# Attention stage: index row, score column and softmax weights moved from SBUF into the spare PSUM bank

A Trainium2 kernel in raw Bass, reviewed for correctness before it was run.

## The reference

~~~python
import numpy as np
import jax
import jax.numpy as jnp
def _softmax(x, axis=-1):
    return jax.nn.softmax(x, axis=axis)
def _gelu(x):
    return jax.nn.gelu(x, approximate=True)
def _silu(x):
    return jax.nn.silu(x)
def _sigmoid(x):
    return jax.nn.sigmoid(x)
def _layernorm(x, axis=-1, eps=1e-05):
    m = jnp.mean(x, axis=axis, keepdims=True)
    v = jnp.var(x, axis=axis, keepdims=True)
    return (x - m) / jnp.sqrt(v + eps)
def _scatter_add(tgt, idx, src, axis=0):
    return tgt.at[idx].add(src)
def _segment_sum(src, seg, n):
    return jax.ops.segment_sum(src, seg, n)
kernel_name = 'mk_gnn_resnorm_d4_gnn_r32_61b624'
def setup_inputs(seed: int=0):
    np.random.seed(seed)
    _w = jnp.asarray
    def _rec_inputs():
        import jax
        import jax.numpy as jnp
        _gk = jax.random.key(seed)
        x = -0.000202 + 1 * jax.random.normal(jax.random.fold_in(_gk, 1), (3125, 64), jnp.float32)
        src = jax.random.randint(jax.random.fold_in(_gk, 2), (100000,), 0, 3125, jnp.int32)
        dst = jax.random.randint(jax.random.fold_in(_gk, 3), (100000,), 0, 3125, jnp.int32)
        _o = jnp.argsort(dst, stable=True)
        src = src[_o]
        dst = dst[_o]
        edge_attr_64 = 0.000189758 + 1.00013 * jax.random.normal(jax.random.fold_in(_gk, 13), (100000, 64), jnp.float32)
        edge_type_8 = jax.random.randint(jax.random.fold_in(_gk, 15), (100000,), 0, 8, jnp.int32)
        return (x, src, dst, edge_attr_64, edge_type_8)
    x, src, dst, edge_attr_64, edge_type_8 = _rec_inputs()
    def _L0_gnn_setup():
        import jax, jax.numpy as jnp
        import numpy as np
        NEG_SLOPE = 0.2
        def _gat_relation(x, src, dst, mask, N, Wr, a_src, a_dst, br):
            h = x @ Wr
            s = h @ a_src
            d = h @ a_dst
            e = jax.nn.leaky_relu(s[src] + d[dst], negative_slope=NEG_SLOPE)
            e = jnp.where(mask, e, -jnp.inf)
            m = jax.ops.segment_max(e, dst, num_segments=N)
            w = jnp.where(mask, jnp.exp(e - m[dst]), 0.0)
            denom = jax.ops.segment_sum(w, dst, num_segments=N)
            alpha = w / denom[dst]
            msg = alpha[:, None] * h[src]
            return jax.ops.segment_sum(msg, dst, num_segments=N) + br
        key = jax.random.key(seed)
        ks = jax.random.split(key, 9)
        N, E, D, F, R = (3125, 50000, 64, 64, 8)
        x = jax.random.normal(ks[0], (N, D), dtype=jnp.float32)
        edge_index = jax.random.randint(ks[1], (2, E), 0, N, dtype=jnp.int32)
        edge_type = jax.random.randint(ks[2], (E,), 0, R, dtype=jnp.int32)
        W_self = jax.random.normal(ks[3], (D, F), dtype=jnp.float32) * 0.1
        b_self = jax.random.normal(ks[4], (F,), dtype=jnp.float32) * 0.1
        W = jax.random.normal(ks[5], (R, D, F), dtype=jnp.float32) * 0.1
        att_src = jax.random.normal(ks[6], (R, F), dtype=jnp.float32) * 0.1
        att_dst = jax.random.normal(ks[7], (R, F), dtype=jnp.float32) * 0.1
        bias = jax.random.normal(ks[8], (R, F), dtype=jnp.float32) * 0.1
        return {'x': x, 'edge_index': edge_index, 'edge_type': edge_type, 'W_self': W_self, 'b_self': b_self, 'W': W, 'att_src': att_src, 'att_dst': att_dst, 'bias': bias}
    _L0_gnn_all = _L0_gnn_setup()
    _L0_gnn_in = {k: v for k, v in _L0_gnn_all.items() if k in ('W_self', 'b_self', 'W', 'att_src', 'att_dst', 'bias')}
    del _L0_gnn_all
    def _L1_gnn_setup():
        import jax, jax.numpy as jnp
        import numpy as np
        N_NODES = 3125
        N_EDGES = 50000
        D_IN = 64
        D_OUT = 64
        key = jax.random.key(seed)
        k1, k2, k3, k4, k5 = jax.random.split(key, 5)
        feat = jax.random.normal(k1, (N_NODES, D_IN), dtype=jnp.float32)
        weight1 = jax.random.normal(k2, (D_IN, D_OUT), dtype=jnp.float32) * (1.0 / np.sqrt(D_IN))
        weight2 = jax.random.normal(k3, (D_IN, D_OUT), dtype=jnp.float32) * (1.0 / np.sqrt(D_IN))
        src = jax.random.randint(k4, (N_EDGES,), 0, N_NODES, dtype=jnp.int32)
        dst = jax.random.randint(k5, (N_EDGES,), 0, N_NODES, dtype=jnp.int32)
        return {'feat': feat, 'weight1': weight1, 'weight2': weight2, 'src': src, 'dst': dst}
    _L1_gnn_all = _L1_gnn_setup()
    _L1_gnn_in = {k: v for k, v in _L1_gnn_all.items() if k in ('weight1', 'weight2')}
    del _L1_gnn_all
    def _L2_gnn_setup():
        import jax, jax.numpy as jnp
        import numpy as np
        N_NODES = 50000
        N_EDGES = 25000
        D = 64
        N_LAYERS = 3
        key = jax.random.key(seed)
        ks = jax.random.split(key, 5)
        x = jax.random.normal(ks[0], (N_NODES, D), dtype=jnp.float32)
        edge_index = jax.random.randint(ks[1], (2, N_EDGES), 0, N_NODES, dtype=jnp.int64)
        scale = 1.0 / np.sqrt(D)
        W_msg = jax.random.normal(ks[2], (N_LAYERS, D, D), dtype=jnp.float32) * scale
        W_self = jax.random.normal(ks[3], (N_LAYERS, D, D), dtype=jnp.float32) * scale
        b = jax.random.normal(ks[4], (N_LAYERS, D), dtype=jnp.float32) * 0.01
        return {'x': x, 'edge_index': edge_index, 'W_msg': W_msg, 'W_self': W_self, 'b': b}
    _L2_gnn_all = _L2_gnn_setup()
    _L2_gnn_in = {k: v for k, v in _L2_gnn_all.items() if k in ('W_msg', 'W_self', 'b')}
    del _L2_gnn_all
    def _L3_gnn_setup():
        import jax, jax.numpy as jnp
        import numpy as np
        N_NODES = 50000
        N_EDGES = 25000
        D_NODE = 64
        D_EDGE = 64
        D_H = 128
        D_U = 32
        D_OUT = 64
        N_GRAPHS = 16
        key = jax.random.key(seed)
        ks = jax.random.split(key, 16)
        x = jax.random.normal(ks[0], (N_NODES, D_NODE), dtype=jnp.float32)
        edge_index = jax.random.randint(ks[1], (2, N_EDGES), 0, N_NODES, dtype=jnp.int64)
        edge_attr = jax.random.normal(ks[2], (N_EDGES, D_EDGE), dtype=jnp.float32)
        u = jax.random.normal(ks[3], (N_GRAPHS, D_U), dtype=jnp.float32)
        batch = jnp.sort(jax.random.randint(ks[4], (N_NODES,), 0, N_GRAPHS, dtype=jnp.int64))
        s = 0.05
        W1 = jax.random.normal(ks[5], (D_H, D_NODE + D_EDGE), dtype=jnp.float32) * s
        b1 = jax.random.normal(ks[6], (D_H,), dtype=jnp.float32) * s
        W2 = jax.random.normal(ks[7], (D_H, D_H), dtype=jnp.float32) * s
        b2 = jax.random.normal(ks[8], (D_H,), dtype=jnp.float32) * s
        Wa = jax.random.normal(ks[9], (D_H, D_NODE + D_H + D_U), dtype=jnp.float32) * s
        ba = jax.random.normal(ks[10], (D_H,), dtype=jnp.float32) * s
        Wb = jax.random.normal(ks[11], (D_OUT, D_H), dtype=jnp.float32) * s
        bb = jax.random.normal(ks[12], (D_OUT,), dtype=jnp.float32) * s
        return {'x': x, 'edge_index': edge_index, 'edge_attr': edge_attr, 'u': u, 'batch': batch, 'W1': W1, 'b1': b1, 'W2': W2, 'b2': b2, 'Wa': Wa, 'ba': ba, 'Wb': Wb, 'bb': bb}
    _L3_gnn_all = _L3_gnn_setup()
    _L3_gnn_in = {k: v for k, v in _L3_gnn_all.items() if k in ('u', 'W1', 'b1', 'W2', 'b2', 'Wa', 'ba', 'Wb', 'bb')}
    del _L3_gnn_all
    return {'x': x, 'src': src, 'dst': dst, 'edge_attr_64': edge_attr_64, 'edge_type_8': edge_type_8, 'L0_gnn_W_self': _L0_gnn_in['W_self'], 'L0_gnn_b_self': _L0_gnn_in['b_self'], 'L0_gnn_W': _L0_gnn_in['W'], 'L0_gnn_att_src': _L0_gnn_in['att_src'], 'L0_gnn_att_dst': _L0_gnn_in['att_dst'], 'L0_gnn_bias': _L0_gnn_in['bias'], 'L1_gnn_weight1': _L1_gnn_in['weight1'], 'L1_gnn_weight2': _L1_gnn_in['weight2'], 'L2_gnn_W_msg': _L2_gnn_in['W_msg'], 'L2_gnn_W_self': _L2_gnn_in['W_self'], 'L2_gnn_b': _L2_gnn_in['b'], 'L3_gnn_u': _L3_gnn_in['u'], 'L3_gnn_W1': _L3_gnn_in['W1'], 'L3_gnn_b1': _L3_gnn_in['b1'], 'L3_gnn_W2': _L3_gnn_in['W2'], 'L3_gnn_b2': _L3_gnn_in['b2'], 'L3_gnn_Wa': _L3_gnn_in['Wa'], 'L3_gnn_ba': _L3_gnn_in['ba'], 'L3_gnn_Wb': _L3_gnn_in['Wb'], 'L3_gnn_bb': _L3_gnn_in['bb']}
def reference(x, src, dst, edge_attr_64, edge_type_8, L0_gnn_W_self, L0_gnn_b_self, L0_gnn_W, L0_gnn_att_src, L0_gnn_att_dst, L0_gnn_bias, L1_gnn_weight1, L1_gnn_weight2, L2_gnn_W_msg, L2_gnn_W_self, L2_gnn_b, L3_gnn_u, L3_gnn_W1, L3_gnn_b1, L3_gnn_W2, L3_gnn_b2, L3_gnn_Wa, L3_gnn_ba, L3_gnn_Wb, L3_gnn_bb):
    import jax
    import jax.numpy as jnp
    def _L0_gnn_ref(x, edge_index, edge_type, W_self, b_self, W, att_src, att_dst, bias):
        import jax, jax.numpy as jnp
        import numpy as np
        NEG_SLOPE = 0.2
        def _gat_relation(x, src, dst, mask, N, Wr, a_src, a_dst, br):
            h = x @ Wr
            s = h @ a_src
            d = h @ a_dst
            e = jax.nn.leaky_relu(s[src] + d[dst], negative_slope=NEG_SLOPE)
            e = jnp.where(mask, e, -jnp.inf)
            m = jax.ops.segment_max(e, dst, num_segments=N)
            w = jnp.where(mask, jnp.exp(e - m[dst]), 0.0)
            denom = jax.ops.segment_sum(w, dst, num_segments=N)
            alpha = w / denom[dst]
            msg = alpha[:, None] * h[src]
            return jax.ops.segment_sum(msg, dst, num_segments=N) + br
        N = x.shape[0]
        R = W.shape[0]
        loops = jnp.arange(N, dtype=edge_index.dtype)
        src = jnp.concatenate([edge_index[0], loops])
        dst = jnp.concatenate([edge_index[1], loops])
        ones_loops = jnp.ones((N,), dtype=bool)
        out = x @ W_self + b_self
        for r in range(R):
            mask = jnp.concatenate([edge_type == r, ones_loops])
            out = out + _gat_relation(x, src, dst, mask, N, W[r], att_src[r], att_dst[r], bias[r])
        return out
    def _L1_gnn_ref(feat, weight1, weight2, src, dst):
        import jax, jax.numpy as jnp
        import numpy as np
        N_NODES = 3125
        N_EDGES = 50000
        D_IN = 64
        D_OUT = 64
        N = feat.shape[0]
        ones_e = jnp.ones(src.shape[0], dtype=feat.dtype)
        out_deg = jnp.clip(jax.ops.segment_sum(ones_e, src, num_segments=N), 1.0)
        feat_n = feat * jax.lax.rsqrt(out_deg)[:, None]
        h_src = feat_n[src]
        copy_sum = jax.ops.segment_sum(h_src, dst, num_segments=N)
        inner_sum = jax.ops.segment_sum(h_src * feat_n[dst], dst, num_segments=N)
        rst = copy_sum @ weight1 + inner_sum @ weight2
        in_deg = jnp.clip(jax.ops.segment_sum(ones_e, dst, num_segments=N), 1.0)
        rst = rst * jax.lax.rsqrt(in_deg)[:, None]
        return rst
    def _L2_gnn_ref(x, edge_index, W_msg, W_self, b):
        import jax, jax.numpy as jnp
        import numpy as np
        N_NODES = 50000
        N_EDGES = 25000
        D = 64
        N_LAYERS = 3
        n = x.shape[0]
        src, dst = (edge_index[0], edge_index[1])
        n_layers = W_msg.shape[0]
        for i in range(n_layers):
            msg = x[src] @ W_msg[i]
            agg = jax.ops.segment_sum(msg, dst, num_segments=n)
            x = x @ W_self[i] + agg + b[i]
            if i < n_layers - 1:
                x = jax.nn.relu(x)
        return x
    def _L3_gnn_ref(x, edge_index, edge_attr, u, batch, W1, b1, W2, b2, Wa, ba, Wb, bb):
        import jax, jax.numpy as jnp
        import numpy as np
        N_NODES = 50000
        N_EDGES = 25000
        D_NODE = 64
        D_EDGE = 64
        D_H = 128
        D_U = 32
        D_OUT = 64
        N_GRAPHS = 16
        row, col = (edge_index[0], edge_index[1])
        h = jnp.concatenate([x[col], edge_attr], axis=1)
        h = jax.nn.relu(h @ W1.T + b1)
        h = jax.nn.relu(h @ W2.T + b2)
        n = x.shape[0]
        summed = jax.ops.segment_sum(h, row, num_segments=n)
        cnt = jax.ops.segment_sum(jnp.ones((h.shape[0],), dtype=h.dtype), row, num_segments=n)
        agg = summed / jnp.maximum(cnt, 1.0)[:, None]
        z = jnp.concatenate([x, agg, u[batch]], axis=1)
        z = jax.nn.relu(z @ Wa.T + ba)
        return z @ Wb.T + bb
    edge_index = jnp.stack([src, dst])
    batch0 = jnp.zeros((3125,), jnp.int32)
    x = _layernorm(x + _L0_gnn_ref(x, edge_index, edge_type_8, L0_gnn_W_self, L0_gnn_b_self, L0_gnn_W, L0_gnn_att_src, L0_gnn_att_dst, L0_gnn_bias), axis=-1)
    x = _layernorm(x + _L1_gnn_ref(x, L1_gnn_weight1, L1_gnn_weight2, src, dst), axis=-1)
    x = _layernorm(x + _L2_gnn_ref(x, edge_index, L2_gnn_W_msg, L2_gnn_W_self, L2_gnn_b), axis=-1)
    x = _layernorm(x + _L3_gnn_ref(x, edge_index, edge_attr_64, L3_gnn_u, batch0, L3_gnn_W1, L3_gnn_b1, L3_gnn_W2, L3_gnn_b2, L3_gnn_Wa, L3_gnn_ba, L3_gnn_Wb, L3_gnn_bb), axis=-1)
    return x
_drawn_inputs = setup_inputs
def setup_inputs(seed=0):
    import zlib
    import numpy as np
    out = dict(_drawn_inputs(seed))
    spreads = {}
    factors = {'edge_attr_64': 8.0,
     'L0_gnn_att_dst': 19.931,
     'L2_gnn_b': 45.351,
     'L3_gnn_b1': 8.0,
     'L3_gnn_W2': 3.07,
     'L3_gnn_b2': 8.0,
     'L3_gnn_ba': 2.878}
    for name, (base, spread) in spreads.items():
        noise = np.random.default_rng([zlib.crc32(name.encode()), seed]).standard_normal(out[name].shape)
        drawn = base * np.exp(spread * noise) if base else spread * noise
        out[name] = jnp.asarray(drawn.astype(out[name].dtype))
    for name, factor in factors.items():
        out[name] = (out[name] * factor).astype(out[name].dtype)
    return out
~~~

## The kernel before

This version passed the check below.

Parts that the change does not touch are left out, as marked.

~~~python
from contextlib import ExitStack
import concourse.bass as bass
from concourse import mybir
from concourse.alu_op_type import AluOpType as ALU
ACT = mybir.ActivationFunctionType
AX = mybir.AxisListType.X
F32 = mybir.dt.float32
BF16 = mybir.dt.bfloat16
F16 = mybir.dt.float16
I32 = mybir.dt.int32
U32 = mybir.dt.uint32
P = 128
N = 3125
E = 100000
D = 64
R = 8
H = 128
DU = 32
NT = -(-N // P)
NP = NT * P
PAD_NODE = -(-N // 16) * 16
EC = -(-E // P)
EP = EC * P
GN = P // R
NG = PAD_NODE // GN + 1
GW = 208
B = 8
NB0 = -(-((E + (NG - 1) * (P - 1)) // P + -(-(EP - E) // P)) // (2 * B)) * 2
NB3 = -(-(EC + NT + 1) // (2 * B)) * 2
NV = P * B
CR = (EP + P) // (17 * P) * P
MW = 7
RW = MW + D
TW = D + 2
UNIT = 4 * P
Q2 = (EP + NT * (UNIT - 1)) // UNIT
HR = 144
JUNK = Q2 * UNIT
RECS = 3
EB = 6
TABLE_LAP = 9
EARLY = (NB3 // EB - TABLE_LAP - 2) * 2 * EB
LAP = 15
LATE = -(-(Q2 - EARLY) // LAP) * LAP
LOADS = 6
BIG = float(2.0 ** 100)
SLOPE = 0.2
EPS = 1e-5
CW = 512
DC = -(-NP // CW)
RING = 6
LONG = 4 * RING
AW = NT * GN
SW = AW + NT
SLOTS = NB0 * B + 1
PG = NP // GN
CG = CW // GN
HELD = 4
WHOLE = (NB0 - RING) // LONG
AHEAD = 1
FIRST_TILES = 12
LEAD = 3
# ... lines 63 to 65 left out
assert NB0 * B <= NV and NB3 * B <= NV and NG < GW
assert RING + LONG * WHOLE + 4 <= NB0 and 2 * P * B <= 2048 and NB0 <= P
class Steps:
    def __init__(self, eng, sem):
# ... lines 70 to 75 left out
class Stage(ExitStack):
# ... lines 77 to 83 left out
    def semaphore(self, name):
        self.sems.append(self.nc.alloc_semaphore(name=name))
        return self.sems[-1]
def edge_keys(nc, k):
    with Stage(nc) as c:
        def sb(name, shape, dt=F32):
            return c.enter_context(nc.sbuf_tensor(name, shape, dt))
        def sem(name):
            return c.semaphore(name)
# ... lines 93 to 111 left out
        hist = c.enter_context(nc.psum_tensor("hist", [P, P], F32))
        folded = c.enter_context(nc.psum_tensor("folded", [P, 512], F32))
# ... lines 114 to 119 left out
        CONSTANTS = 7
# ... lines 121 to 142 left out
        rows = sb("rows", [P, 4, R, TW])
        score = sb("score", [P, NT, 2, R])
        h_ps = c.enter_context(nc.psum_tensor("h_ps", [P, 2, CW], F32))
        s_ps = c.enter_context(nc.psum_tensor("s_ps", [P, 2, CW], F32))
        w_ps = c.enter_context(nc.psum_tensor("w_ps", [P, CW], F32))
# ... lines 148 to 178 left out
        def _(pool):
            step = Steps(pool, const_step)
            nc.gpsimd.iota(k.iota_row[:], [[1, P]], base=0, channel_multiplier=0,
                           allow_small_or_imprecise_dtypes=True)
            nc.gpsimd.iota(k.visit_col[:], [[1, B]], base=0, channel_multiplier=B,
                           allow_small_or_imprecise_dtypes=True)
            nc.gpsimd.iota(k.iota_low[:], [[1, P]], base=0, channel_multiplier=0,
                           allow_small_or_imprecise_dtypes=True)
            nc.gpsimd.iota(k.iota_wide[:], [[1, AW]], base=0, channel_multiplier=0,
# ... lines 188 to 233 left out
        def _(dve):
# ... lines 235 to 248 left out
            v.tensor_tensor(high_hot[:], high[:].unsqueeze(2).to_broadcast([P, 784, 16]),
                            k.iota_row[:, 0:16].unsqueeze(1).to_broadcast([P, 784, 16]),
                            ALU.is_equal).then_inc(hot_ready, 1)
            v.tensor_tensor(low_hot[:], low[:].unsqueeze(2).to_broadcast([P, 784, 16]),
                            k.iota_row[:, 0:16].unsqueeze(1).to_broadcast([P, 784, 16]),
                            ALU.is_equal).then_inc(hot_ready, 1)
            v.tensor_copy(src_f[:], src_i[:]).then_inc(key_step, 1)
            v.tensor_copy(dst_f[:], dst_i[:]).then_inc(key_step, 1)
# ... lines 257 to 301 left out
            for i, (counts, w) in enumerate(((cnt, GW), (cnt3, GW // 8))):
# ... lines 303 to 321 left out
                if i == 0:
                    step(v.tensor_scalar(scrap[:], ends[:], 0.0, float(SLOTS), ALU.is_equal, ALU.mult))
                    step(v.scalar_tensor_tensor(scrap[:], ends[:], -1.0, scrap[:], ALU.add, ALU.add))
                    step(v.tensor_copy(k.final_row[:, 8:8 + GW], scrap[0:1, :]))
# ... lines 326 to 346 left out
        def _(act):
# ... lines 348 to 350 left out
            for t in range(NT):
# ... lines 352 to 355 left out
                nc.scalar.copy(rows[:, t % 4, :, D + 1:TW], s_ps[:, t % 2, 0:R].unsqueeze(2)).then_inc(row_ready, 1)
                nc.scalar.copy(score[:, t], s_ps[:, t % 2, 0:2 * R].rearrange("p (w r) -> p w r", w=2)).then_inc(row_ready, 1)
                act.wait_ge(row_ready, 3 * t + 3)
                act.dma_start(k.table[t * P * R:(t + 1) * P * R, :].rearrange("(p r) f -> p (r f)", r=R),
                              rows[:, t % 4].rearrange("p r f -> p (r f)")).then_inc(row_written[t % 4], 16)
            for w in range(2):
                act.dma_start(k.score_row[w].rearrange("(t p r) -> p t r", p=P, r=R),
                              score[:, :, w, :]).then_inc(score_written, 16)
            act.wait_ge(score_written, 32)
            for i in range(4):
# ... lines 366 to 398 left out
def node_tables(nc, k):
    with Stage(nc) as c:
        def sb(name, shape, dt=F32):
            return c.enter_context(nc.sbuf_tensor(name, shape, dt))
        def sem(name):
            return c.semaphore(name)
# ... lines 405 to 413 left out
        v_ps = c.enter_context(nc.psum_tensor("v_ps", [P, 4, CW], F32))
        self_ps = c.enter_context(nc.psum_tensor("self_ps", [P, 4, CW], F32))
# ... lines 416 to 446 left out
        def _(dve):
# ... lines 448 to 457 left out
            for a in range(2):
                step(v.tensor_scalar(visit_hot[:, a, :], group_b[0:100, :], hundred[0:100, a:a + 1], None, ALU.is_equal))
            fresh = k.fresh[:, :, 0]
            v.memset(k.fresh[:, :, 1:2], 0.0).then_inc(fresh_ready, 1)
            step(v.tensor_tensor(fresh, group_b[:], prev_b[:], ALU.not_equal))
            step(v.tensor_scalar(fresh, fresh, -BIG, None, ALU.mult))
            step(v.tensor_copy(k.group_v[:], group_b[:]))
            dve.wait_ge(self_ready, 1)
# ... lines 466 to 480 left out
def group_records(nc, k):
    with Stage(nc) as c:
        def sb(name, shape, dt=F32):
            return c.enter_context(nc.sbuf_tensor(f"gr_{name}", shape, dt))
        def sem(name):
            return c.semaphore(f"gr_{name}")
# ... lines 487 to 496 left out
        before = c.enter_context(nc.psum_tensor("gr_before", [P, CW], F32))
        column = c.enter_context(nc.psum_tensor("gr_column", [P, CW], F32))
# ... lines 499 to 552 left out
        def _(dve):
# ... lines 554 to 556 left out
            def body(j, first):
                ch.wait()
                v.tensor_tensor(hot[:], k.group_f[:, bass.ds(j, 1)].to_broadcast([P, GW]), iota_group[:],
                                ALU.is_equal).then_inc(hot_ready, 1)
                dve.wait_ge(counted, j + 1)
                ch.step(v.tensor_tensor(places[:], before[:, 0:GW], next_place[:], ALU.add))
# ... lines 563 to 590 left out
class Turn:
    def __init__(self, o, it=None):
        self.o, self.it = o, it
    def __call__(self, per, more=0):
        return self.o * per + more if self.it is None else self.it * (LONG * per) + (self.o * per + more)
    def round(self, d):
        r = (self.o + d) // RING
        return r if self.it is None else self.it * (LONG // RING) + r
    def pairs(self, d):
        r = (self.o + d) // 2
        return r if self.it is None else self.it * (LONG // 2) + r
    def has(self, d):
        return self.it is not None or 0 <= self.o + d < NB0
    def after(self, d):
        return self.o >= d
def turns(eng, first, step):
    for o in range(first, RING):
        step(Turn(o))
    with eng.Fori(0, WHOLE) as it:
        for o in range(LONG):
            step(Turn(RING + o, it))
    for o in range(RING + LONG * WHOLE, NB0 + 2):
        step(Turn(o))
def attention(nc, k):
    with Stage(nc) as c:
        def sb(name, shape, dt=F32):
            return c.enter_context(nc.sbuf_tensor(f"at_{name}", shape, dt))
        def ps(name, shape, dt=F32):
            return c.enter_context(nc.psum_tensor(name, shape, dt))
        def sem(name):
            return c.semaphore(f"at_{name}")
        rec = sb("rec_s", [P, RING, B, MW])
        hs = sb("hs", [P, RING, B, TW])
        key = sb("key", [P, 2, 2, B])
        miss = sb("miss", [P, 2, B, P])
        far = sb("far", [P, 2, B, P])
        low_hot = sb("src_low_hot", [P, 2, B, P], F16)
        pair_hot = sb("pair_hot", [P, 2, B, SW], F16)
        count = sb("count_s", [P, 2, B + 1, SW], F16)
        hit = sb("hit", [P, 2, B, P])
        hit_t = sb("hit_t", [P, 2, B, P], BF16)
        run = sb("run", [P, 2, B, 2])
        lrelu = sb("lrelu", [P, 2, B, 2])
        best_rest = sb("best_rest", [P, 2, B])
        pick = sb("pick", [P, 2, 6, B], BF16)
        drawn = sb("drawn", [P, 2, B, 2])
        fade_in = sb("fade_in", [P, 2, B])
        fade = sb("fade", [P, 3, B])
        zed = sb("zed", [P, 2, B])
        lz = sb("lz", [P, 2, B])
        weight = sb("weight", [P, 2, B])
        hw = sb("hw", [P, 2, B, TW])
        masked = ps("masked", [P, B, P])
        picked = ps("picked", [P, CW])
        sums = ps("sums_ps", [P, 2, CW])
        near = ps("near_ps", [P, 2, CW])
        rec_loaded = [sem(f"rec_loaded{s}") for s in range(RING)]
        gathered = [sem(f"gathered{s}") for s in range(RING)]
        best_step, zed_step, key_step = sem("best_step"), sem("zed_step"), sem("key_step")
        parts_step = sem("parts_step")
        hot_ready, far_ready, masked_ready, top_ready = (sem("hot_ready"), sem("far_ready"), sem("masked_ready"),
                                                            sem("top_ready"))
        hit_ready, hit_t_ready, fade_asked, fade_ready = (sem("hit_ready"), sem("hit_t_ready"), sem("fade_asked"),
                                                          sem("fade_ready"))
        pick_ready, picked_ready, zed_taken, weight_asked = (sem("pick_ready"), sem("picked_ready"), sem("zed_taken"),
                                                             sem("weight_asked"))
        weight_ready, hw_ready, sums_ready, acc_step = (sem("weight_ready"), sem("hw_ready"), sem("sums_ready"),
                                                        sem("acc_step"))
        near_ready, count_ready, count_written = (sem("near_ready"), sem("count_ready"),
                                                  [sem("count_written0"), sem("count_written1")])
        deg_added, dst_copied = sem("deg_added"), sem("dst_copied")
        iota_ready, run_start, passed = sem("iota_ready"), sem("run_start"), sem("passed")
        acc_loaded, rec_written = sem("acc_loaded"), sem("records_written")
        iota_high = sb("iota_high", [P, NT])
        block = c.enter_context(nc.Block())
        A_LOOP = LONG // RING
        PARTS = WHOLE * A_LOOP
        @block.sync
        def _(sp):
            def load(n, d):
                s = (n.o + d) % RING
                _, offs = nc.values_load_multi_w_load_instructions(
                    k.att_row[0:1, 0, bass.ds(n(B, d * B), B)], engines=[mybir.EngineType.SP],
                    min_val=0, max_val=EP, skip_runtime_bounds_check_because="clamped to the table's end")
                if n.after(RING - d):
                    sp.wait_ge(gathered[s], n.round(d) * (16 * B))
                    sp.sem_inc(passed, 1)
                    sp.wait_ge(hot_ready, n(1, d + 1 - RING))
                for u in range(B):
                    sp.dma_start(rec[:, s, u, :], k.meta[bass.ds(offs[u], P), :]).then_inc(rec_loaded[s], 16)
# ... lines 681 to 687 left out
            def step(n):
                if n.has(4):
                    load(n, 4)
                if n.it is not None and n.o % RING == 0:
                    records(n.it * A_LOOP + (n.o // RING - 1), CR)
            for o in range(4):
                load(Turn(o), 0)
# ... lines 695 to 701 left out
        def _(pool):
            def step(n):
                if not n.has(0):
                    return
                s = n.o % RING
                pool.wait_ge(rec_loaded[s], (n.round(0) + 1) * (16 * B))
                if n.after(RING):
                    pool.wait_ge(hw_ready, n(1, 1 - RING))
                pool.sem_inc(passed, 1)
                for u in range(B):
                    if n.after(LEAD):
                        pool.wait_ge(near_ready, n(B, u + 1 - LEAD * B))
                        pool.sem_inc(passed, 1)
                    pool.indirect_dma_start(hs[:, s, u, :], None, k.table,
                                            bass.IndirectOffsetOnAxis(rec[:, s, u, 0:1].bitcast(U32), 0)
                                            ).then_inc(gathered[s], 16)
            nc.gpsimd.iota(iota_high[:], [[1, NT]], base=0, channel_multiplier=0,
                           allow_small_or_imprecise_dtypes=True).then_inc(iota_ready, 1)
            turns(pool, 0, step)
        @block.scalar
        def _(act):
            a = nc.scalar
            def turned(n, d, h):
# ... lines 725 to 730 left out
                a.activation(hit_t[:, s, half], masked[:, half], ACT.Identity, bias=k.ones_f[:, 0:1],
                             scale=1.0 / BIG).then_inc(hit_t_ready, 1)
            def hits(n, h):
                s, half = n.o % 2, slice(4 * h, 4 * h + 4)
                if h == 0:
                    act.wait_ge(far_ready, n(1, 1))
                    if n.after(2):
                        act.wait_ge(sums_ready, n(1, -1))
                a.activation(hit[:, s, half], far[:, s, half], ACT.Identity, bias=k.ones_f[:, 0:1],
                             scale=1.0 / BIG).then_inc(hit_ready, 1)
            def keep(n, d, i):
                if i == 0 and n.after(2 - d):
# ... lines 743 to 749 left out
            def step(n):
                if n.has(1):
                    keep(n, 1, 0)
                    keep(n, 1, 1)
                if n.has(-1):
                    act.wait_ge(weight_asked, n(1))
                    a.activation(weight[:, (n.o + 1) % 2], lz[:, (n.o + 1) % 2], ACT.Exp).then_inc(weight_ready, 1)
                if n.has(1):
                    keep(n, 1, 2)
                if n.has(0):
                    hits(n, 0)
                if n.has(1):
                    keep(n, 1, 3)
                if n.has(0):
                    act.wait_ge(fade_asked, n(1, 1))
                    a.activation(fade[:, n.o % 3], fade_in[:, n.o % 2], ACT.Exp).then_inc(fade_ready, 1)
                if n.has(1):
                    keep(n, 1, 4)
                if n.has(0):
                    hits(n, 1)
                if n.has(1):
                    keep(n, 1, 5)
                    turned(n, 1, 0)
# ... lines 773 to 778 left out
        def _(pe):
            def scores(n, d, h):
# ... lines 781 to 784 left out
                for u in range(4 * h, 4 * h + 4):
                    t = pe.transpose(masked[:, u, :], far[:, (n.o + d) % 2, u, :], k.ident[:])
                t.then_inc(masked_ready, 1)
            def picks(n, h):
# ... lines 789 to 832 left out
            def step(n):
                if n.has(1):
                    carries(n, 1)
                    pe.wait_ge(hot_ready, n(1, 2))
                    counts(n, 1, 0)
                if n.has(-2):
                    gather_sums(n, -2, 0)
                if n.has(1):
                    counts(n, 1, 1)
                if n.has(-2):
                    gather_sums(n, -2, 1)
                if n.has(1):
                    counts(n, 1, 2)
                    scores(n, 1, 0)
                    counts(n, 1, 3)
                    scores(n, 1, 1)
                    counts(n, 1, 4)
                if n.has(0):
                    picks(n, 0)
                if n.has(1):
                    counts(n, 1, 5)
                if n.has(0):
                    picks(n, 1)
                if n.has(1):
                    counts(n, 1, 6)
                    counts(n, 1, 7)
            turns(pe, -1, step)
        @block.vector
        def _(dve):
            v = nc.vector
            def pairs(n, d, u):
                return v.tensor_scalar(pair_hot[:, (n.o + d) % 2, u, 0:AW], k.iota_wide[:],
                                       rec[:, (n.o + d) % RING, u, 1:2], None, ALU.is_equal)
            def update(groups, n, d, u):
                a = k.acc[:, bass.ds(groups[u], 1), :].rearrange("p g f -> p (g f)")
                if n.after(1 - d) or u:
                    dve.wait_ge(acc_step, n(B, d * B + u))
                v.scalar_tensor_tensor(a, a, fade[:, (n.o + d) % 3, u:u + 1],
                                       sums[:, u // 4, (u % 4) * TW:(u % 4 + 1) * TW], ALU.mult, ALU.add
                                       ).then_inc(acc_step, 1)
            def step(n):
                here, back, next2, past = n.has(0), n.has(-1), n.has(2), n.has(-2)
                s, w = n.o % 2, (n.o + 1) % 2
                vis = bass.ds(n(B), B) if here else None
                if here:
                    dve.wait_ge(masked_ready, n(2, 2))
                    dve.wait_ge(hit_t_ready, n(2, 2))
                    v.tensor_reduce(k.self_top[:, vis, 1], masked[:], AX, ALU.max).then_inc(top_ready, 1)
                if n.has(1):
                    q = (n.o + 1) % RING
                    dve.wait_ge(gathered[q], (n.round(1) + 1) * (16 * B))
                    dve.wait_ge(key_step, n(2, 4))
                    if n.after(1):
                        dve.wait_ge(hit_ready, n(2))
                    v.scalar_tensor_tensor(far[:, w], miss[:, w], -BIG, hs[:, q, :, D + 1:D + 2].to_broadcast([P, B, P]),
                                           ALU.mult, ALU.add).then_inc(far_ready, 1)
                if back:
                    dve.wait_ge(picked_ready, n(1))
                    v.tensor_reduce(drawn[:, w], picked[:, 0:6 * B].rearrange("p (u w i) -> p u w i", w=2, i=3), AX,
                                    ALU.add).then_inc(zed_taken, 1)
                if here:
                    dve.wait_ge(top_ready, n(1, 1))
                    v.tensor_tensor_scan(run[:, s].rearrange("p u i -> p (u i)"),
                                         k.fresh[:, vis, :].rearrange("p u i -> p (u i)"),
                                         k.self_top[:, vis, :].rearrange("p u i -> p (u i)"), run[:, w, B - 1, 1:2],
                                         ALU.add, ALU.max).then_inc(best_step, 1)
                if back:
                    dve.wait_ge(zed_taken, n(1))
                    v.tensor_tensor(zed[:, w], hs[:, (n.o - 1) % RING, :, D + 1], drawn[:, w, :, 0], ALU.add).then_inc(zed_step, 1)
                if here:
                    dve.wait_ge(best_step, n(2, 1))
# ... lines 904 to 925 left out
                if next2:
                    m, q = n.o % 2, (n.o + 2) % RING
                    dve.wait_ge(rec_loaded[q], (n.round(2) + 1) * (16 * B))
                    if n.after(0):
                        dve.wait_ge(near_ready, n(B, B))
                    v.scalar_tensor_tensor(key[:, m], k.group_v[:, bass.ds(n(B, 2 * B), B)].unsqueeze(1).to_broadcast([P, 2, B]), -float(P),
                                           rec[:, q, :, 4:6].rearrange("p u c -> p c u"), ALU.mult, ALU.add).then_inc(key_step, 1)
                if here:
                    dve.wait_ge(parts_step, n(4, 3))
                    v.tensor_copy(pick[:, s, 4], best_rest[:, s]).then_inc(parts_step, 1)
                if next2:
                    dve.wait_ge(key_step, n(2, 5))
                    v.tensor_tensor(miss[:, m], key[:, m, 0].unsqueeze(2).to_broadcast([P, B, P]), k.iota_row[:].unsqueeze(1).to_broadcast([P, B, P]),
                                    ALU.not_equal).then_inc(key_step, 1)
                if here:
                    dve.wait_ge(parts_step, n(4, 4))
                    v.tensor_tensor(pick[:, s, 5], best_rest[:, s], pick[:, s, 4], ALU.subtract).then_inc(pick_ready, 1)
                if next2:
                    v.tensor_tensor(pair_hot[:, m, :, AW:SW], rec[:, q, :, 6].unsqueeze(2).to_broadcast([P, B, NT]),
                                    iota_high[:].unsqueeze(1).to_broadcast([P, B, NT]), ALU.is_equal)
                    v.tensor_tensor(low_hot[:, m], key[:, m, 1].unsqueeze(2).to_broadcast([P, B, P]),
                                    k.iota_low[:].unsqueeze(1).to_broadcast([P, B, P]), ALU.is_equal)
                if here:
                    dve.wait_ge(count_ready, n(B, B))
                    v.tensor_tensor(k.out_deg[:], k.out_deg[:], near[:, s, AW:SW], ALU.add).then_inc(deg_added, 1)
                if past:
                    groups = nc.values_load_multi_w_load_instructions(
                        k.att_row[0:1, 1, bass.ds(n(B, -2 * B), B)], engines=[mybir.EngineType.DVE],
                        min_val=0, max_val=NG, skip_runtime_bounds_check_because="clamped to the spare group")[1]
                    dve.wait_ge(sums_ready, n(1, -1))
                    dve.wait_ge(fade_ready, n(1, -1))
                for u in range(B):
                    if past:
                        update(groups, n, -2, u)
# ... lines 960 to 962 left out
                            ins.then_inc(hot_ready, 1)
                    if back and u == 3:
                        dve.wait_ge(weight_ready, n(1))
                        v.tensor_tensor(hw[:, w], hs[:, (n.o - 1) % RING],
                                        weight[:, w].unsqueeze(2).to_broadcast([P, B, TW]), ALU.mult).then_inc(hw_ready, 1)
            v.memset(k.zero_f[:], 0.0).then_inc(run_start, 1)
            v.memset(run[:, 1, B - 1, 1:2], -BIG).then_inc(run_start, 1)
            v.memset(count[:, :, B, :], 0.0).then_inc(run_start, 1)
            v.memset(count[:, :, 0:B, AW:SW], 0.0).then_inc(run_start, 1)
            v.memset(k.out_deg[:], 0.0).then_inc(run_start, 1)
            dve.wait_ge(run_start, 5)
            dve.wait_ge(iota_ready, 1)
            dve.wait_ge(acc_loaded, 16)
            turns(dve, -2, step)
            dve.wait_ge(acc_step, NB0 * B)
            dve.wait_ge(deg_added, NB0)
def finish_attention(nc, k):
    with Stage(nc) as c:
        def sb(name, shape, dt=F32):
            return c.enter_context(nc.sbuf_tensor(name, shape, dt))
        def sem(name):
            return c.semaphore(name)
        inv = sb("inv", [P, NG - 1])
        by_group = sb("by_group", [GN, NT, 8, D])
        summed = sb("att_summed", [P, NT, D])
        group_ps = c.enter_context(nc.psum_tensor("group_ps", [P, 3, CW], F32))
        total_ps = c.enter_context(nc.psum_tensor("total_ps", [P, CW], F32))
# ... lines 990 to 1058 left out
def layernorm(nc, k, name, x_t=None, ahead=()):
    with Stage(nc) as c:
        def sb(n, shape, dt=F32):
            return c.enter_context(nc.sbuf_tensor(f"{name}_{n}", shape, dt))
        def sem(n):
            return c.semaphore(f"{name}_{n}")
# ... lines 1065 to 1068 left out
        turned = c.enter_context(nc.psum_tensor(f"{name}_turned", [P, 7, CW], F32))
# ... lines 1070 to 1131 left out
def neighbour_sum(nc, k, layer, order):
# ... lines 1133 to 1136 left out
    with Stage(nc) as c:
        def sb(n, shape, dt=F32):
            return c.enter_context(nc.sbuf_tensor(f"{name}_{n}", shape, dt))
        def sem(n):
            return c.semaphore(f"{name}_{n}")
        S = 5
        M = D + 1 if degree else D
# ... lines 1144 to 1146 left out
        total = c.enter_context(nc.psum_tensor(f"{name}_total", [P, 6, CW], F32))
        extra_ps = c.enter_context(nc.psum_tensor(f"{name}_extra_ps", [P, CW], F32))
# ... lines 1149 to 1369 left out
def degree_layer(nc, k):
    with Stage(nc) as c:
        def sb(n, shape, dt=F32):
            return c.enter_context(nc.sbuf_tensor(f"deg_{n}", shape, dt))
        def sem(n):
            return c.semaphore(f"deg_{n}")
        M = D + 1
# ... lines 1377 to 1381 left out
        turned = c.enter_context(nc.psum_tensor("deg_turned", [P, 7, CW], F32))
# ... lines 1383 to 1441 left out
def message_layers(nc, k, orders):
    with Stage(nc) as c:
        def sb(n, shape, dt=F32):
            return c.enter_context(nc.sbuf_tensor(f"msg_{n}", shape, dt))
        def sem(n):
            return c.semaphore(f"msg_{n}")
        L, S = 3, 5
# ... lines 1449 to 1457 left out
        total = c.enter_context(nc.psum_tensor("msg_total", [P, 3, CW], F32))
        prod = c.enter_context(nc.psum_tensor("msg_prod", [P, 2, CW], F32))
        turned = c.enter_context(nc.psum_tensor("msg_turned", [P, 2, CW], F32))
        extra_ps = c.enter_context(nc.psum_tensor("msg_extra_ps", [P, CW], F32))
# ... lines 1462 to 1729 left out
def edge_tables(nc, k):
    with Stage(nc) as c:
        def sb(n, shape, dt=F32):
            return c.enter_context(nc.sbuf_tensor(f"et_{n}", shape, dt))
        def sem(n):
            return c.semaphore(f"et_{n}")
# ... lines 1736 to 1746 left out
        ps = c.enter_context(nc.psum_tensor("et_ps", [P, 7, CW], F32))
# ... lines 1748 to 1770 left out
        def _(pe):
            def turn(q):
# ... lines 1773 to 1775 left out
                for t in range(t0, t1):
                    m = pe.transpose(ps[0:D, q, (t % 4) * P:(t % 4 + 1) * P], k.x_n[:, t, :], k.ident[:])
                m.then_inc(turned, 1)
            def product(q):
# ... lines 1780 to 1783 left out
                for t in range(t0, t1):
                    m = pe.matmul(ps[:, q, (t % 4) * H:(t % 4 + 1) * H], k.x_t[:, t * P:(t + 1) * P], w1a[:], start=True,
                                  stop=True)
                m.then_inc(y_ready, 1)
# ... lines 1788 to 1793 left out
        def _(act):
            a = nc.scalar
            def columns(q):
                act.wait_ge(turned, q + 1)
                a.copy(k.x_t[:, q * CW:q * CW + cols[q]], ps[0:D, q, 0:cols[q]]).then_inc(x_copied, 1)
            def first(q):
                t0, t1 = tiles(q)
                act.wait_ge(y_ready, q + 1)
                a.copy(k.y[:, t0:t1, 0], ps[:, q, 0:(t1 - t0) * H].rearrange("p (t h) -> p t h", h=H)).then_inc(first_copied, 1)
            def second(q):
                t0, t1 = tiles(q)
# ... lines 1805 to 1817 left out
        def _(dve):
# ... lines 1819 to 1841 left out
            def remainder(q):
                t0, t1 = tiles(q)
                dve.wait_ge(first_copied, q + 1)
                v.tensor_tensor(rest[:, q % 2, 0:t1 - t0], ps[:, q, 0:(t1 - t0) * H].rearrange("p (t h) -> p t h", h=H),
                                k.y[:, t0:t1, 0], ALU.subtract).then_inc(rest_ready, 1)
            def third(q):
# ... lines 1848 to 1869 left out
def edge_loop(nc, k):
    with Stage(nc) as c:
        def sb(n, shape, dt=F32):
            return c.enter_context(nc.sbuf_tensor(f"el_{n}", shape, dt))
        def ps(n, shape, dt=F32):
            return c.enter_context(nc.psum_tensor(f"el_{n}", shape, dt))
        def sem(n):
            return c.semaphore(f"el_{n}")
        rec, pair, rec_loaded = k.el_rec, k.el_pair, k.el_loaded
        ends = sb("ends", [P, 2, B, 5])
        near = sb("near", [P, 2, B])
        miss = sb("miss", [P, 2, B, P], BF16)
        hit_t = sb("hit_t", [P, 2, B, P], BF16)
        low = sb("low", [P, 2, B])
# ... lines 1884 to 1898 left out
        rows = sb("rows", [P, 4, 4, HR])
        miss_t = ps("miss_t", [P, B, P], BF16)
        ea_ps = ps("ea_ps", [P, CW])
        h1_ps = ps("h1_ps", [P, CW])
# ... lines 1903 to 1930 left out
        LAPS = NB3 // EB
        FIRST, RUN, DRAIN = "first", "run", "drain"
# ... lines 1933 to 2151 left out
        def _(dve):
            v = nc.vector
            ch = Chain(dve, step_sem)
            def ends_of(it, o, start):
# ... lines 2156 to 2163 left out
                v.tensor_tensor(miss[:, s], near[:, s].unsqueeze(2).to_broadcast([P, B, P]),
                                k.iota_row[:].unsqueeze(1).to_broadcast([P, B, P]), ALU.not_equal).then_inc(miss_ready, 1)
                ch.wait()
                ch.step(v.scalar_tensor_tensor(valid[:, s], near[:, s], float(P), low[:, s], ALU.is_lt, ALU.mult))
# ... lines 2168 to 2225 left out
            def quad_hots(it, some):
                for i in some:
# ... lines 2228 to 2230 left out
                    v.tensor_tensor(quad_hot[:, i % 4], quad_rows[:, i % LOADS, :, H:H + 1].to_broadcast([P, 4, P]),
                                    k.iota_row[:].unsqueeze(1).to_broadcast([P, 4, P]), ALU.is_equal).then_inc(quad_hot_ready, 1)
            def nth_load(it, i):
                per = 16 * (2 * EB // LOADS)
# ... lines 2235 to 2282 left out
def tile_sums(nc, k):
    with Stage(nc) as c:
        def sb(n, shape, dt=F32):
            return c.enter_context(nc.sbuf_tensor(f"ts_{n}", shape, dt))
        def sem(n):
            return c.semaphore(f"ts_{n}")
        rows = sb("rows", [P, LOADS, 4, HR])
        hot = sb("hot", [P, 4, 4, P])
        sum_ps = c.enter_context(nc.psum_tensor("ts_sum_ps", [P, 4, CW], F32))
# ... lines 2292 to 2294 left out
        LAPS = LATE // LAP
# ... lines 2296 to 2340 left out
        def _(dve):
            v = nc.vector
            def hots(it, o, first):
# ... lines 2344 to 2346 left out
                v.tensor_tensor(hot[:, o % 4], rows[:, o % LOADS, :, H:H + 1].to_broadcast([P, 4, P]),
                                k.iota_row[:].unsqueeze(1).to_broadcast([P, 4, P]), ALU.is_equal).then_inc(hot_ready, 1)
            def add(it, o, tile, first):
                dve.wait_ge(summed, it * LAP + (o + 1))
# ... lines 2351 to 2371 left out
def node_update(nc, k, out):
    with Stage(nc) as c:
        def sb(n, shape, dt=F32):
            return c.enter_context(nc.sbuf_tensor(f"nu_{n}", shape, dt))
        def sem(n):
            return c.semaphore(f"nu_{n}")
        T = ((0, 8), (8, 16), (16, NT))
        G = len(T)
# ... lines 2380 to 2389 left out
        ps = c.enter_context(nc.psum_tensor("nu_ps", [P, 7, CW], F32))
        ps_u = c.enter_context(nc.psum_tensor("nu_ps_u", [P, CW], F32))
# ... lines 2392 to 2452 left out
        def _(act):
            def means(g):
                for q in chunks(g):
                    act.wait_ge(turned, q + 1)
                    nc.scalar.copy(mean_t[:, q * CW:q * CW + cols[q]], ps[:, q, 0:cols[q]]).then_inc(mean_copied, 1)
            def relu(g):
                for q in chunks(g):
# ... lines 2460 to 2487 left out
        def _(dve):
# ... lines 2489 to 2496 left out
            def centre(g):
                t0, t1 = T[g]
                for q in chunks(g):
                    a, b = 4 * q, min(4 * q + 4, NT)
                    dve.wait_ge(back, q + 1)
                    v.tensor_tensor(k.pre[:, a:b, :], k.x_n[:, a:b, :],
                                    ps[:, q, 0:(b - a) * D].rearrange("p (t m) -> p t m", m=D), ALU.add).then_inc(pre_done, 1)
                dve.wait_ge(pre_done, chunks(g)[-1] + 1)
                pre, wide = k.pre[:, t0:t1, :], [P, t1 - t0, D]
# ... lines 2506 to 2530 left out
def gnn_stack_kernel(nc, x_rows, x_cols, src, dst, edge_type, edge_attr, w_cat, w_t, att_src, att_dst,
# ... lines 2532 to 2540 left out
    def dram(name, shape, dt=F32):
        return nc.dram_tensor(name, shape, dt, kind="Internal").ap()
# ... lines 2543 to 2554 left out
    with ExitStack() as c:
        def sb(name, shape, dt=F32):
            return c.enter_context(nc.sbuf_tensor(name, shape, dt))
# ... lines 2558 to 2593 left out
        with ExitStack() as c0:
            def sb0(name, shape, dt=F32):
                return c0.enter_context(nc.sbuf_tensor(name, shape, dt))
            k.w_self = sb0("w_self", [D, D])
            k.biases = sb0("biases", [R + 1, D])
            with ExitStack() as ck:
                k.group_f = ck.enter_context(nc.sbuf_tensor("group_f", [P, EC], F32))
                k.starts = ck.enter_context(nc.sbuf_tensor("starts", [P, GW], F32))
                edge_keys(nc, k)
                group_records(nc, k)
            with ExitStack() as c1:
                def sb1(name, shape, dt=F32):
                    return c1.enter_context(nc.sbuf_tensor(name, shape, dt))
# ... lines 2607 to 2616 left out
        with ExitStack() as c2:
            def sb2(name, shape, dt=F32):
                return c2.enter_context(nc.sbuf_tensor(name, shape, dt))
# ... lines 2620 to 2622 left out
            k.chunk_loaded = [c2.enter_context(nc.semaphore(f"chunk_loaded{s}")) for s in range(HELD)]
# ... lines 2624 to 2634 left out
        with ExitStack() as c3:
            def sb3(name, shape, dt=F32):
                return c3.enter_context(nc.sbuf_tensor(name, shape, dt))
# ... lines 2638 to 2647 left out
            k.el_loaded = [c3.enter_context(nc.semaphore(f"el_rec_loaded{s}")) for s in range(RECS)]
# ... lines 2649 to 2652 left out
def layout(i):
# ... lines 2654 to 2658 left out
    arrays = {
# ... lines 2660 to 2668 left out
        "b2_rows": np.tile(i["L3_gnn_b2"][None], (3, 1)),
# ... lines 2670 to 2673 left out
def kernel(**inputs):
# ... lines 2675 to 2679 left out
    for name, a in layout({name: np.asarray(a) for name, a in inputs.items()}).items():
        arrays[f"in_{name}"] = a
        args.append(nc.dram_tensor(f"in_{name}", a.shape, mybir.dt.from_np(a.dtype), kind="ExternalInput").ap())
    args.append(nc.dram_tensor("out", (N, D), F32, kind="ExternalOutput").ap())
# ... lines 2684 to 2686 left out
~~~

## The change

The attention loop's Vector instructions often read two SBUF tensors, which takes the SBUF read interface shared with GpSimd while GpSimd is issuing the indirect gathers. The change puts the 0..127 index row, the gathered score column and the exponentiated weights in the one PSUM bank the stage left unused. `far`, `miss`, `low_hot` and `hw` then each take one operand from SBUF and one from PSUM. The index row is copied once before the loop, the score column is copied each turn, and ScalarE writes the weights straight into PSUM.

~~~diff
--- before.py
+++ after.py
@@ -637,14 +637,16 @@
         fade_in = sb("fade_in", [P, 2, B])
         fade = sb("fade", [P, 3, B])
         zed = sb("zed", [P, 2, B])
         lz = sb("lz", [P, 2, B])
-        weight = sb("weight", [P, 2, B])
         hw = sb("hw", [P, 2, B, TW])
         masked = ps("masked", [P, B, P])
         picked = ps("picked", [P, CW])
         sums = ps("sums_ps", [P, 2, CW])
         near = ps("near_ps", [P, 2, CW])
+        side = ps("side_ps", [P, CW])
+        iota_ps, weight, score = (side[:, 0:P], side[:, P:P + 2 * B].rearrange("p (s u) -> p s u", u=B),
+                                  side[:, 2 * P:2 * P + 2 * B].rearrange("p (s u) -> p s u", u=B))
         rec_loaded = [sem(f"rec_loaded{s}") for s in range(RING)]
         gathered = [sem(f"gathered{s}") for s in range(RING)]
         best_step, zed_step, key_step = sem("best_step"), sem("zed_step"), sem("key_step")
         parts_step = sem("parts_step")
@@ -659,8 +661,9 @@
         near_ready, count_ready, count_written = (sem("near_ready"), sem("count_ready"),
                                                   [sem("count_written0"), sem("count_written1")])
         deg_added, dst_copied = sem("deg_added"), sem("dst_copied")
         iota_ready, run_start, passed = sem("iota_ready"), sem("run_start"), sem("passed")
+        iota_copied, score_copied = sem("iota_copied"), sem("score_copied")
         acc_loaded, rec_written = sem("acc_loaded"), sem("records_written")
         iota_high = sb("iota_high", [P, NT])
         block = c.enter_context(nc.Block())
         A_LOOP = LONG // RING
@@ -873,19 +876,22 @@
             def step(n):
                 here, back, next2, past = n.has(0), n.has(-1), n.has(2), n.has(-2)
                 s, w = n.o % 2, (n.o + 1) % 2
                 vis = bass.ds(n(B), B) if here else None
+                if n.has(1):
+                    q = (n.o + 1) % RING
+                    dve.wait_ge(gathered[q], (n.round(1) + 1) * (16 * B))
+                    v.tensor_copy(score[:, w], hs[:, q, :, D + 1]).then_inc(score_copied, 1)
                 if here:
                     dve.wait_ge(masked_ready, n(2, 2))
                     dve.wait_ge(hit_t_ready, n(2, 2))
                     v.tensor_reduce(k.self_top[:, vis, 1], masked[:], AX, ALU.max).then_inc(top_ready, 1)
                 if n.has(1):
-                    q = (n.o + 1) % RING
-                    dve.wait_ge(gathered[q], (n.round(1) + 1) * (16 * B))
                     dve.wait_ge(key_step, n(2, 4))
+                    dve.wait_ge(score_copied, n(1, 2))
                     if n.after(1):
                         dve.wait_ge(hit_ready, n(2))
-                    v.scalar_tensor_tensor(far[:, w], miss[:, w], -BIG, hs[:, q, :, D + 1:D + 2].to_broadcast([P, B, P]),
+                    v.scalar_tensor_tensor(far[:, w], miss[:, w], -BIG, score[:, w].unsqueeze(2).to_broadcast([P, B, P]),
                                            ALU.mult, ALU.add).then_inc(far_ready, 1)
                 if back:
                     dve.wait_ge(picked_ready, n(1))
                     v.tensor_reduce(drawn[:, w], picked[:, 0:6 * B].rearrange("p (u w i) -> p u w i", w=2, i=3), AX,
@@ -934,18 +940,18 @@
                     dve.wait_ge(parts_step, n(4, 3))
                     v.tensor_copy(pick[:, s, 4], best_rest[:, s]).then_inc(parts_step, 1)
                 if next2:
                     dve.wait_ge(key_step, n(2, 5))
-                    v.tensor_tensor(miss[:, m], key[:, m, 0].unsqueeze(2).to_broadcast([P, B, P]), k.iota_row[:].unsqueeze(1).to_broadcast([P, B, P]),
+                    v.tensor_tensor(miss[:, m], key[:, m, 0].unsqueeze(2).to_broadcast([P, B, P]), iota_ps.unsqueeze(1).to_broadcast([P, B, P]),
                                     ALU.not_equal).then_inc(key_step, 1)
                 if here:
                     dve.wait_ge(parts_step, n(4, 4))
                     v.tensor_tensor(pick[:, s, 5], best_rest[:, s], pick[:, s, 4], ALU.subtract).then_inc(pick_ready, 1)
                 if next2:
                     v.tensor_tensor(pair_hot[:, m, :, AW:SW], rec[:, q, :, 6].unsqueeze(2).to_broadcast([P, B, NT]),
                                     iota_high[:].unsqueeze(1).to_broadcast([P, B, NT]), ALU.is_equal)
                     v.tensor_tensor(low_hot[:, m], key[:, m, 1].unsqueeze(2).to_broadcast([P, B, P]),
-                                    k.iota_low[:].unsqueeze(1).to_broadcast([P, B, P]), ALU.is_equal)
+                                    iota_ps.unsqueeze(1).to_broadcast([P, B, P]), ALU.is_equal)
                 if here:
                     dve.wait_ge(count_ready, n(B, B))
                     v.tensor_tensor(k.out_deg[:], k.out_deg[:], near[:, s, AW:SW], ALU.add).then_inc(deg_added, 1)
                 if past:
@@ -971,8 +977,10 @@
             v.memset(count[:, :, 0:B, AW:SW], 0.0).then_inc(run_start, 1)
             v.memset(k.out_deg[:], 0.0).then_inc(run_start, 1)
             dve.wait_ge(run_start, 5)
             dve.wait_ge(iota_ready, 1)
+            v.tensor_copy(iota_ps, k.iota_row[:]).then_inc(iota_copied, 1)
+            dve.wait_ge(iota_copied, 1)
             dve.wait_ge(acc_loaded, 16)
             turns(dve, -2, step)
             dve.wait_ge(acc_step, NB0 * B)
             dve.wait_ge(deg_added, NB0)
~~~

## The check

The check is the build for the chip, then a run in the instruction-level simulator with its race detector on. The run must end, and the outputs must be finite and agree with the reference within bounds. The ways it can end:

A. it passes
B. a data race: two accesses to the same memory (SBUF, PSUM or DRAM) that nothing orders, a PSUM bank conflict among them
C. a semaphore race: a wait that different increments can meet, or an increment or clear that is not ordered with a wait and can change what the wait sees
D. deadlock or hang: instructions wait on each other for ever, whether the build finds the cycle, the simulator stops, or the run times out
E. NaN or inf turns up in an output or on the way
F. wrong values: finite, but they differ from the reference by more than the check allows
G. a read of memory that was never written or still holds another tile's data, or an access out of bounds
H. the build refuses the kernel: no space, an operand or instruction that the hardware rules do not allow, or a check of the builder such as low-precision accumulation
I. the chip stops the program with an error

## The review, before the run

**Bank sharing in `side` (highest risk).** `side` is `[P, CW]` fp32, exactly one 2 KiB bank on all partitions. It holds `iota_ps` (columns 0–127), `weight` (128–143) and `score` (256–271). The columns are disjoint, so no bytes race. PSUM must be ordered by bank and quadrant, however. The Trainium skill's PSUM page says two engines on one bank and quadrant collide even at different columns.

Two engines now use this bank. ScalarE writes it with `a.activation(weight[:, (n.o + 1) % 2], lz[...], ACT.Exp)`. VectorE touches it in the score copy, `far`, `miss`, `low_hot` and `hw`.

Turn o in the steady state runs as follows:
- ScalarE's Exp waits only for `weight_asked >= o`. That increment should come from the `lz` step, which is not shown but most likely sits in VectorE's omitted block before `key`.
- VectorE then issues `key`, the `pick` copies, `miss` (1024 elements per partition, reading `iota_ps`) and `low_hot` (1024 more, reading `iota_ps`).
- VectorE waits for `weight_ready >= o` only at `u == 3` of the update loop, after both of those reads.

VectorE's visible waits between the ask and `low_hot` are on `rec_loaded`, `near_ready`, `key_step` and `parts_step`. None of them implies that turn o's Exp is done. `near_ready n(B, B)` covers counts for index o, made in PE's turn o−1.

In the other direction, ScalarE's two `keep` calls before Exp concern index o+1, whose hots VectorE finished in turn o−1. They do not hold Exp behind `miss` or `low_hot` of turn o. Exp's write is therefore unordered with both reads from turn 1 onward.

When `weight` was in SBUF this overlap was legal. The older code appears to respect the bank rule. It waits for `hit_t_ready` before reducing `masked`, and for `count_ready` before reading `near`, although `near_ready` had already been awaited.

**Score copy and `far`.** `score_copied` rises once per turn with `has(1)`, starting at turn −1, so it reaches o+2 in turn o. The wait is `n(1, 2)`, also o+2. Safe. The slot is rewritten two turns later. By then turn o+1 has waited for `masked_ready`, whose transposes needed that `far`. These accesses also follow the previous turn's `weight_ready` wait.

**Index row.** It is copied once, and `dve.wait_ge(iota_copied, 1)` precedes the loop. `iota_row` and `iota_low` are both built with `[[1, P]]`, base 0, so the substitution keeps the values.

**Weight reuse.** Byte ordering is unchanged from the SBUF version: two halves, with the same ask and ready semaphores.

**Moved `gathered` wait.** It now precedes the `masked` reduction. The gather for index o+1 needs `hw_ready` up to o−4 and `near_ready` through index o−2, which PE finishes in turn o−3. Neither needs turn o's reduction, so no cycle forms.

**`hs` reuse.** The score copy reads `hs` earlier in VectorE order than the `hw` whose increment releases the slot. Safe.

**Space.** `masked` takes 2 banks, `picked` 1, `sums` 2, `near` 2 and `side` 1, which is all 8. `node_tables` already uses 8, so nothing outside the stages holds a bank.

**Operand rules.** Each changed Vector instruction has exactly one PSUM tensor input. Every PSUM write is fp32. GpSimd and DMA never touch `side`. The views have the right shapes: `[P, B]` per half, then broadcast.

**Numerics and initialisation.** All values in `side` are fp32. Every region is written before it is read.

**Least trust:** ScalarE's Exp into `weight`, against VectorE's `iota_ps` reads in `miss` and `low_hot`. Giving `weight` back its SBUF tensor would leave `side` to VectorE alone. The remaining doubt is whether the detector works at bank granularity.

Chances: A 14%, B 77%, C 2%, D 2%, E 1%, F 1%, G 1%, H 1%, I 1%.

Forecast: B

## The result

The version failed with a data race.

~~~text
PsumBankConflict: PSUM bank conflict (core 0): DVE READ(side_ps) and the earlier Activation WRITE(side_ps) both use PSUM bank 7, partitions 0-31, and nothing orders them: the earlier instruction is Activation instruction #133 and engine DVE is only synchronized with Activation instructions through #128. Two engines may not access one 2048-byte PSUM bank within the same 32-partition quadrant at the same time, reads included and whether or not their bytes overlap (here partitions 0-127 on Activation and 0-127 on DVE): the bank is one single-ported RAM per partition and the hardware does not arbitrate. On trn2 the NEFF runs to completion and NRT reports TRAINIUM_NC_ERROR_TYPE_PSUM_COLLISION (NRT_EXEC_COMPLETED_WITH_ERR, code 1004), a colliding read can return corrupted data and a colliding Activation or DVE write is mostly dropped; measured for every pairing of a PE write, an Activation read or write and a DVE read or write in one block, clean across quadrants and across banks. Order the two with a semaphore wait, or put them on different banks. (neuron-cc's scheduler fences such pairs, in a pass concourse does not run; Tile serializes the accesses to each PSUM bank.)
Prior Instruction I-6989 : ACT Activation wait:S[at_weight_asked]>=1 out=[dt.float32@side_ps_set+128:[[512, 128], [1, 8]]] in=[dt.float32@at_lz_set:[[16, 128], [1, 8]], 0, 1, 0] func=ActivationFunctionType.Exp  update:S[at_weight_ready]++1
Current Instruction I-13740 : DVE TensorTensor wait:S[at_key_step]>=7 out=[dt.float32@at_miss_set+1024:[[2048, 128], [1, 1024]]] in=[dt.float32@at_key_set+16:[[32, 128], [1, 8], [0, 128]], dt.float32@side_ps_set:[[512, 128], [0, 8], [1, 128]]] op=AluOpType.not_equal  update:S[at_key_step]++1
~~~

## The repair

A later version passed the same check. Against the failing version:

~~~diff
--- before.py
+++ after.py
@@ -632,26 +632,26 @@
         run = sb("run", [P, 2, B, 2])
         lrelu = sb("lrelu", [P, 2, B, 2])
         best_rest = sb("best_rest", [P, 2, B])
         pick = sb("pick", [P, 2, 6, B], BF16)
         drawn = sb("drawn", [P, 2, B, 2])
         fade_in = sb("fade_in", [P, 2, B])
         fade = sb("fade", [P, 3, B])
         zed = sb("zed", [P, 2, B])
         lz = sb("lz", [P, 2, B])
+        weight = sb("weight", [P, 2, B])
         hw = sb("hw", [P, 2, B, TW])
         masked = ps("masked", [P, B, P])
         picked = ps("picked", [P, CW])
         sums = ps("sums_ps", [P, 2, CW])
         near = ps("near_ps", [P, 2, CW])
         side = ps("side_ps", [P, CW])
-        iota_ps, weight, score = (side[:, 0:P], side[:, P:P + 2 * B].rearrange("p (s u) -> p s u", u=B),
-                                  side[:, 2 * P:2 * P + 2 * B].rearrange("p (s u) -> p s u", u=B))
+        iota_ps, score = side[:, 0:P], side[:, P:P + 2 * B].rearrange("p (s u) -> p s u", u=B)
         rec_loaded = [sem(f"rec_loaded{s}") for s in range(RING)]
         gathered = [sem(f"gathered{s}") for s in range(RING)]
         best_step, zed_step, key_step = sem("best_step"), sem("zed_step"), sem("key_step")
         parts_step = sem("parts_step")
         hot_ready, far_ready, masked_ready, top_ready = (sem("hot_ready"), sem("far_ready"), sem("masked_ready"),
                                                             sem("top_ready"))
         hit_ready, hit_t_ready, fade_asked, fade_ready = (sem("hit_ready"), sem("hit_t_ready"), sem("fade_asked"),
                                                           sem("fade_ready"))
         pick_ready, picked_ready, zed_taken, weight_asked = (sem("pick_ready"), sem("picked_ready"), sem("zed_taken"),
~~~

## Which parts matter

Each of these was run through the same check:

- only the part of the repair at lines 641 to 641 (from `hw = sb("hw", [P, 2, B, TW])`) of the failing version: failed with a data race, as before

## Why

**The fault.** `side = ps("side_ps", [P, CW])` is one 2 KiB PSUM bank on all 128 partitions. The change places three views in it: `iota_ps` at columns 0–127, `weight` at 128–143 and `score` at 256–271. The bytes are disjoint, but the bank is shared by two engines. ScalarE writes it in `a.activation(weight[:, (n.o + 1) % 2], lz[:, (n.o + 1) % 2], ACT.Exp)`. VectorE reads it in `miss` and `low_hot` through `iota_ps`.

**The trip, counted out.** The reported read waits for `at_key_step >= 7`. The code's wait is `dve.wait_ge(key_step, n(2, 5))`, so 2·o + 5 = 7 gives turn 1. The output offset `miss_set+1024` is half 1, which agrees with `m = n.o % 2`.

The reported write waits for `at_weight_asked >= 1`. The code's wait is `act.wait_ge(weight_asked, n(1))`, so this too is turn 1. Its output `side_ps_set+128` is half 0, which agrees with `(n.o + 1) % 2`. Turn 1 is the first with `n.has(-1)`, so this is the first Exp into `weight`; the Exp into `fade` already runs in turn 0.

**Why nothing orders them.** VectorE's only visible wait for this Exp is `dve.wait_ge(weight_ready, n(1))`, at `back and u == 3`. In VectorE's order that comes after `miss` and `low_hot` of the same turn. The visible waits before `miss` are on other engines' older work or on VectorE's own steps. One example is `near_ready` at `n(B, B)` = 16, which, by the order of the `counts` calls, PE should reach in its turn 0 (the increment itself is not printed). The report agrees: VectorE is synchronized with ScalarE only through #128, and the Exp is #133.

In the other direction, Exp starts once ScalarE's two `keep` calls before it are issued and `weight_asked` is reached, and the report, in which Exp is the earlier of the two, shows that this does not place it after `miss`. The line that raises `weight_asked` is not printed above, so its exact place is not shown. By the code, `low_hot` in the same turn is exposed in the same way, although the report names only `miss`.

**The repair.** Two lines work together. `weight = sb("weight", [P, 2, B])` gives the weights an SBUF tensor again. The rewritten assignment, `iota_ps, score = ...`, stops binding `weight` to a view of `side`.

The run of the first part alone failed as before. The old tuple assignment follows it and rebinds `weight` to the PSUM view, so Exp still writes bank 7. The second part alone was not run; by the code it would leave `weight` without any definition in the stage.

With both parts, ScalarE has no visible access to `side`, and VectorE is the bank's only visible user. The conflict is removed, not hidden. Exp now writes SBUF while the index-row reads stay in PSUM, and the `weight` bytes keep their `weight_asked` / `weight_ready` pair, as in the version that passed.

**What has nothing to do with it.** `score` moves from column 256 to 128. VectorE both writes and reads it, so its column does not affect this conflict; leaving it at 256 was not run. The `score` copy, the moved `gathered` wait and the index-row copy remain in the passing version unchanged.

The cost is that `hw` again takes both inputs from SBUF, so that one instruction loses the relief the change sought.

**Not settled.** Keeping `weight` in PSUM and waiting for `weight_ready` before `miss` might also order the pair; not run.

## On a chip

It would do harm whenever the two accesses overlap in time: by the Trainium skill's PSUM page, a ScalarE access and a VectorE access to one bank and quadrant collide even at disjoint columns, the run ends with status 1004, a colliding read can return wrong data, while a write that collides only with a read was measured to land intact. Here that could spoil `miss` or `low_hot`. That nothing orders the two rests on the code and the tool message; no run above shows how often they would overlap on a chip.

## The review in hindsight

The review named the fault, the pair of instructions and the letter. The deciding step was to refuse disjoint columns as an answer: "The columns are disjoint, so no bytes race. PSUM must be ordered by bank and quadrant, however."

It then walked VectorE's order from `weight_asked` to the `weight_ready` wait at `u == 3`, and found `miss` and `low_hot` lying between them. Its claim "unordered with both reads from turn 1 onward" matches the counts in the report, 2·1 + 5 = 7 and `weight_asked >= 1`.

It placed the increment of `weight_asked` in lines not printed and said so. The doubt it left open, whether the detector works at bank granularity, is answered by the message, which names bank 7 and says that overlapping bytes are not required. The remedy it suggested, giving `weight` its SBUF tensor back, is what the passing version does.

## What to carry to other kernels

When a buffer moves from SBUF into a PSUM bank that holds other views, list every engine that touches any view of that bank, and order each cross-engine pair by bank and quadrant, not by bytes. A producer–consumer semaphore that was enough in SBUF may protect no more than its own bytes; look for accesses to neighbouring views that lie between the ask and the wait. When taking a view out again, check that no later assignment rebinds the name, as the failed partial repair shows.
